# A change to a kernel

A Trainium2 kernel in raw Bass. Each change is traced through the code before it is run; then its result is given, and at the end why.

## The inputs

From the reference program:

~~~python
kernel_name = 'mk_gnn_preln_d4_gnn_r8_3ec969'
~~~

The reference program's inputs, by name, type and shape:

~~~text
x: float32 [12500, 32]
src: int32 [200000]
dst: int32 [200000]
edge_attr_32: float32 [200000, 32]
L0_gnn_W: float32 [64, 32]
L0_gnn_b: float32 [32]
L1_gnn_lin0_w: float32 [32, 32]
L1_gnn_lin0_b: float32 [32]
L1_gnn_en1_w: float32 [128, 32]
L1_gnn_en1_b: float32 [128]
L1_gnn_en2_w: float32 [1024, 128]
L1_gnn_en2_b: float32 [1024]
L1_gnn_conv_bias: float32 [32]
L1_gnn_gru_wih: float32 [96, 32]
L1_gnn_gru_whh: float32 [96, 32]
L1_gnn_gru_bih: float32 [96]
L1_gnn_gru_bhh: float32 [96]
L2_gnn_eps: float32 [1]
~~~

## The kernel

This version passes the check below. Parts that the changes do not touch are left out, as marked.

~~~python
import concourse.bass as bass
from concourse import mybir
from contextlib import ExitStack
N, E, D, KF, STEPS = 12500, 200000, 32, 128, 6
EDGES = 128
W = 12
GT = 10
SL = W * GT
T_REAL = -(-E // EDGES)
G = -(-T_REAL // GT)
T = G * GT
RB = -(-T // 128)
MAXP = -(-EDGES // W)
P = 125
NB = N // P
NC2 = NB + 2
ZROW = G * SL
PAD_DST = 1 << 20
WIN = 128
EPS = 1e-5
def bass_gnn(nc, x, srcg, src_t, dst_t, dst_rows, ef_e, ef_t, w0, b0, lin0, lin0_b, en1, en1_b,
             en2, en2_b, conv_b, wih, whh, bih, bhh, eps, out):
    f32, i32 = mybir.dt.float32, mybir.dt.int32
    ALU, ACT, AX = mybir.AluOpType, mybir.ActivationFunctionType, mybir.AxisListType
    with ExitStack() as ctx:
        def sb(name, shape, dt=f32):
            return ctx.enter_context(nc.sbuf_tensor(name, shape, dt))
        def sem(name):
            return ctx.enter_context(nc.semaphore(name))
        def dram(name, shape, dt=f32):
            return nc.dram_tensor(name, shape, dt, kind="Internal").ap()
        feat = dram("feat", (N, D))
        slots33 = dram("slots33", (ZROW + 1, D + 1))
        slots32 = dram("slots32", (ZROW + 1, D))
        ehid = dram("ehid", (G, 128, GT * KF))
        rowtab = dram("rowtab", (RB * 128, 2 * EDGES))
        slotnode = dram("slotnode", (MAXP, (G + 1) * SL))
        slotnode0 = dram("slotnode0", (1, T * W))
        nodesum = dram("nodesum", (N + WIN, D))
        nodew = dram("nodew", (N + WIN, 2))
        homes = dram("homes", (MAXP, P, NB), i32)
        ident = sb("ident", [128, 128])
        iota_w = sb("iota_w", [128, W])
        rank_t = sb("rank_t", [128, T])
        w_t = sb("w_t", [128, T])
        xcur = sb("xcur", [P, NB, D])
        hcur = sb("hcur", [P, NB, D])
        agg = sb("agg", [P, NB, D])
        aggw = sb("aggw", [P, NB, 2])
        dstrel_t = sb("dstrel_t", [128, T])
        gsel = sb("gsel", [128, G, 2])
        gbase_i = sb("gbase_i", [1, G], i32)
        iota_n = sb("iota_n", [128, WIN])
        dense = sb("dense", [1, 1], i32)
        gat = sb("gat", [P, NB, D + 1])
        tmp = sb("tmp", [P, NB, D])
        home = sb("home", [P, NB], i32)
        cnt = sb("cnt", [P, NB])
        dis = sb("dis", [P, NB])
        mean = sb("mean", [P, NB])
        rstd = sb("rstd", [P, NB])
        eps_sb = sb("eps_sb", [P, 1])
        ln_eps = sb("ln_eps", [P, 1])
        w2 = sb("w2", [128, D, D])
        b2x4 = sb("b2x4", [4 * D, D])
        last_tile = sb("last_tile", [SL, SL])
        npass = sb("npass", [1, 1], i32)
        pool_tick = sb("pool_tick", [1, 4])
        zrow = sb("zrow", [1, 256])
        bd_a = sb("bd_a", [128, 4 * D])
        bd_b = sb("bd_b", [128, 4 * D])
        bd_lin = sb("bd_lin", [128, 4 * D])
        bd_ih = sb("bd_ih", [128, 4 * 3 * D])
        bd_hh = sb("bd_hh", [128, 4 * 3 * D])
        bias0 = sb("bias0", [P, D])
        bias_lin = sb("bias_lin", [P, D])
        bias_conv = sb("bias_conv", [4 * D, 1])
        bias_ih = sb("bias_ih", [P, 3 * D])
        bias_hh = sb("bias_hh", [P, 3 * D])
        ps = [ctx.enter_context(nc.psum_tensor(f"bank{k}", [128, 512], f32)) for k in range(8)]
        def wait(eng, s, v):
            if not isinstance(v, int) or v > 0:
                eng.wait_ge(s, v)
        def close(sems, gathers=()):
            for s in gathers:
                nc.gpsimd.dma_reset(range(s.num, s.num + 1))
                nc.gpsimd.sem_clear(s)
            for s in sems:
                nc.gpsimd.sem_clear(s)
            nc.all_engine_barrier()
        class Chain:
            def __init__(self, eng, s):
                self.eng, self.s, self.n = eng, s, 0
            def __call__(self, ins):
                ins.then_inc(self.s, 1)
                self.n += 1
                self.eng.wait_ge(self.s, self.n)
        with ExitStack() as ph:
            def sbp(name, shape, dt=f32):
                return ph.enter_context(nc.sbuf_tensor(name, shape, dt))
            drow_i = sbp("drow_i", [128, RB, EDGES], i32)
            fnode = sbp("fnode", [128, RB, EDGES])
            rank = sbp("rank", [128, RB, EDGES])
            slotn = sbp("slotn", [128, RB, W])
            junk = sbp("junk", [128, EDGES])
            junks = sbp("junks", [128, 4, EDGES])
            t0n = sbp("t0n", [P, NC2])
            c1 = sbp("c1", [P, NC2])
            d1 = sbp("d1", [P, NC2])
            idx1 = sbp("idx1", [P, NC2], i32)
            nodeid = sbp("nodeid", [P, NC2])
            rp = sbp("rp", [P, NC2])
            rr = sbp("rr", [P, NB])
            crosses = sbp("crosses", [P, NB])
            f_a = sbp("f_a", [P, NB])
            f_b = sbp("f_b", [P, NB])
            f_c = sbp("f_c", [P, NB])
            fint = sbp("fint", [P, NB], i32)
            s_in, s_zero, s_pool, s_ch, s_rk, s_tr, s_rt, s_done = [
                sem(n) for n in ("inputs_in", "zeroed", "pool_made", "dve_chain", "ranks_ready",
                                 "rank_transposed", "row_table_written", "setup_stored")]
            s_fb, s_t1, s_g1, s_u1, s_ev = [sem(n) for n in (
                "firsts_in", "tile_of_node", "tile_row_in", "tile_row_used", "rank_evacuated")]
            s_bd = sem("diagonals_in")
            lastspan = sbp("lastspan", [1, 1])
            maxshift = sbp("maxshift", [1, 1])
            sub = ExitStack()
            drow = sub.enter_context(nc.sbuf_tensor("drow", [128, RB, EDGES], f32))
            first = sub.enter_context(nc.sbuf_tensor("first", [128, RB, EDGES], f32))
            fdst = sub.enter_context(nc.sbuf_tensor("fdst", [128, RB, EDGES], f32))
            tcol_i = sub.enter_context(nc.sbuf_tensor("tcol_i", [128, 2, T], i32))
            tbc_i = sub.enter_context(nc.sbuf_tensor("tbc_i", [128, T], i32))
            base = sub.enter_context(nc.sbuf_tensor("base", [128, G], f32))
            shift = sub.enter_context(nc.sbuf_tensor("shift", [128, G], f32))
            part = sub.enter_context(nc.sbuf_tensor("part", [128, 1], f32))
            with nc.Block() as block:
                @block.sync
                def _(sp):
                    sp.dma_start(drow_i[:, :, :], dst_rows.rearrange("(r p) e -> p r e", p=128)).then_inc(s_in, 16)
                    sp.dma_start(tcol_i[:, 0, :], src_t[:, :]).then_inc(s_in, 16)
                    sp.dma_start(tcol_i[:, 1, :], dst_t[:, :]).then_inc(s_in, 16)
                    sp.dma_start(tbc_i[:, :], dst_t[0:1, :].to_broadcast([128, T])).then_inc(s_in, 16)
                    sp.dma_start(xcur[:, :, :], x.rearrange("(p b) d -> p b d", p=P)).then_inc(s_in, 16)
                    for dst, vec in ((bias0, b0), (bias_lin, lin0_b),
                                     (bias_ih, bih), (bias_hh, bhh), (eps_sb, eps)):
                        sp.dma_start(dst[:, :], vec[None, :].to_broadcast([P, vec.shape[0]])).then_inc(s_in, 16)
                    sp.dma_start(w2[:, :, :].rearrange("k i o -> k (i o)"), en2[:, :]).then_inc(s_in, 16)
                    for c in range(4):
                        sp.dma_start(b2x4[D * c:D * c + D, :], en2_b.rearrange("(i o) -> i o", o=D)).then_inc(s_in, 16)
                        sp.dma_start(bias_conv[D * c:D * c + D, :], conv_b.rearrange("(i o) -> i o", o=1)).then_inc(s_in, 16)
                    sp.wait_ge(s_zero, 5)
                    for j in range(4):
                        rows = slice(D * j, D * j + D)
                        for bd, w_in in ((bd_a, w0[0:D, :]), (bd_b, w0[D:2 * D, :]), (bd_lin, lin0)):
                            sp.dma_start(bd[rows, D * j:D * j + D], w_in).then_inc(s_bd, 16)
                        for bd, w_in in ((bd_ih, wih), (bd_hh, whh)):
                            sp.dma_start(bd[rows, 2 * D * j:2 * D * j + 2 * D], w_in[:, 0:2 * D]).then_inc(s_bd, 16)
                            sp.dma_start(bd[rows, 8 * D + D * j:8 * D + D * j + D], w_in[:, 2 * D:3 * D]).then_inc(s_bd, 16)
                    sp.wait_ge(s_rk, 1)
                    rt = rowtab.rearrange("(r p) (h e) -> p r h e", p=128, h=2)
                    sp.dma_start(rt[:, :, 0, :], drow[:, :, :]).then_inc(s_rt, 16)
                    sp.dma_start(rt[:, :, 1, :], fdst[:, :, :]).then_inc(s_rt, 16)
                    sp.wait_ge(s_zero, 6)
                    sp.dma_start(slots33[ZROW:ZROW + 1, :], zrow[0:1, 0:D + 1]).then_inc(s_done, 16)
                    sp.dma_start(slots32[ZROW:ZROW + 1, :], zrow[0:1, 0:D]).then_inc(s_done, 16)
                    sp.wait_ge(s_rt, 32)
                    sp.wait_ge(s_done, 32)
                    sp.wait_ge(s_bd, 16 * 28)
                @block.gpsimd
                def _(pool):
                    pool.memset(ident[:, :], 0.0).then_inc(s_pool, 1)
                    pool.memset(last_tile[:, :], 1.0).then_inc(s_pool, 1)
                    pool.memset(pool_tick[:, :], 0.0).then_inc(s_pool, 1)
                    pool.iota(iota_w[:, :], [[1, W]], base=0, channel_multiplier=0,
                              allow_small_or_imprecise_dtypes=True).then_inc(s_pool, 1)
                    pool.iota(nodeid[:, :], [[1, NC2]], base=0, channel_multiplier=NB,
                              allow_small_or_imprecise_dtypes=True).then_inc(s_pool, 1)
                    pool.iota(iota_n[:, :], [[1, WIN]], base=0, channel_multiplier=0,
                              allow_small_or_imprecise_dtypes=True).then_inc(s_pool, 1)
                    pool.iota(part[:, :], [[0, 1]], base=0, channel_multiplier=1,
                              allow_small_or_imprecise_dtypes=True).then_inc(s_pool, 1)
                    pool.wait_ge(s_pool, 7)
                    pool.affine_select(out=ident[:, :], in_=ident[:, :], compare_op=ALU.not_equal, fill=1.0,
                                       base=0, pattern=[[-1, 128]], channel_multiplier=1).then_inc(s_pool, 1)
                    pool.affine_select(out=last_tile[:, :], in_=last_tile[:, :], compare_op=ALU.is_ge, fill=0.0,
                                       base=-(SL - W), pattern=[[0, SL]], channel_multiplier=1).then_inc(s_pool, 1)
                    pool.wait_ge(s_pool, 9)
                @block.vector
                def _(dve):
                    link = Chain(dve, s_ch)
                    for t in (bd_a, bd_b, bd_lin, bd_ih, bd_hh):
                        dve.memset(t[:, :], 0.0).then_inc(s_zero, 1)
                    dve.memset(zrow[:, :], 0.0).then_inc(s_zero, 1)
                    dve.memset(ln_eps[:, :], EPS)
                    dve.memset(first[:, :, 0:1], 0.0)
                    link(dve.memset(junk[:, :], 1.0))
                    dve.wait_ge(s_in, 16 * 19)
                    dve.tensor_tensor(w_t[:, :], tcol_i[:, 0, :], tcol_i[:, 1, :], ALU.not_equal)
                    link(dve.tensor_copy(drow[:, :, :], drow_i[:, :, :]))
                    link(dve.tensor_tensor(first[:, :, 1:EDGES], drow[:, :, 1:EDGES], drow[:, :, 0:EDGES - 1],
                                           ALU.not_equal))
                    for r in range(RB):
                        last = dve.tensor_tensor_scan(rank[:, r, :], junk[:, :], first[:, r, :], 0.0, ALU.mult, ALU.add)
                    link(last)
                    link(dve.tensor_scalar(fdst[:, :, :], drow[:, :, :], float(PAD_DST // 2), -5000.0,
                                           ALU.is_ge, ALU.mult))
                    dve.memset(first[:, :, 0:1], 1.0)
                    link(dve.tensor_tensor(rank[:, :, :], rank[:, :, :], fdst[:, :, :], ALU.add))
                    link(dve.scalar_tensor_tensor(fnode[:, :, :], drow[:, :, :], 1.0, first[:, :, :], ALU.add, ALU.mult))
                    link(dve.tensor_scalar(fdst[:, :, :], first[:, :, :], -float(PAD_DST + 1), float(PAD_DST),
                                           ALU.mult, ALU.add))
                    dve.tensor_tensor(fdst[:, :, :], fdst[:, :, :], fnode[:, :, :], ALU.add).then_inc(s_rk, 1)
                    link(dve.tensor_copy(base[:, :], tbc_i[:, 0:T:GT]))
                    link(dve.memset(base[:, 0:1], 0.0))
                    dve.tensor_copy(gbase_i[:, :], base[0:1, :])
                    dve.tensor_tensor(dstrel_t[:, :].rearrange("p (g j) -> p g j", j=GT),
                                      tcol_i[:, 1, :].rearrange("p (g j) -> p g j", j=GT),
                                      base[:, :, None].to_broadcast([128, G, GT]), ALU.subtract)
                    dve.memset(shift[:, 0:1], -1.0)
                    dve.tensor_scalar(gsel[:, :, 0:1].rearrange("p g o -> p (g o)"), base[:, :], 1.0, None, ALU.add)
                    dve.tensor_scalar(lastspan[:, :], base[0:1, G - 1:G], -1.0, float(N), ALU.mult, ALU.add)
                    link(dve.tensor_tensor(shift[:, 1:G], base[:, 1:G], base[:, 0:G - 1], ALU.subtract))
                    dve.wait_ge(s_pool, 9)
                    dve.tensor_scalar(gsel[:, :, 1:2].rearrange("p g o -> p (g o)"), shift[:, :], part[:, 0:1], None,
                                      ALU.is_equal)
                    link(dve.tensor_reduce(maxshift[:, :], shift[0:1, :], AX.X, ALU.max))
                    for r in range(RB):
                        n = min(128, T - 128 * r)
                        dve.wait_ge(s_tr, r + 1)
                        last = dve.tensor_copy(rank_t[:, 128 * r:128 * r + n], ps[r % 8][:, 0:n])
                        last.then_inc(s_ev, 1)
                    dve.wait_ge(s_ev, RB)
                @block.tensor
                def _(pe):
                    pe.wait_ge(s_pool, 9)
                    pe.wait_ge(s_rk, 1)
                    for r in range(RB):
                        if r >= 8:
                            pe.wait_ge(s_ev, r - 7)
                        pe.transpose(ps[r % 8][:, 0:128], rank[:, r, :], ident[:, :]).then_inc(s_tr, 1)
            sub.close()
            rmax = sbp("rmax", [128, 1])
            rall = sbp("rall", [128, 1])
            thr = sbp("thr", [1, MAXP - 1])
            npf = sbp("npf", [1, 1])
            okf = sbp("okf", [1, 3])
            s_cc, s_rm, s_ra, s_th, s_sz, s_s0 = [sem(n) for n in (
                "dve_chain_2", "rank_max", "rank_max_all", "thresholds", "slot_nodes_0", "slot_nodes_0_written")]
            with nc.Block() as block:
                @block.gpsimd
                def _(pool):
                    pool.iota(thr[:, :], [[W, MAXP - 1]], base=W, channel_multiplier=0,
                              allow_small_or_imprecise_dtypes=True).then_inc(s_th, 1)
                    pool.wait_ge(s_rm, 1)
                    pool.partition_all_reduce(rall[:, :], rmax[:, :], 128, bass.bass_isa.ReduceOp.max).then_inc(s_ra, 1)
                @block.vector
                def _(dve):
                    link = Chain(dve, s_cc)
                    dve.tensor_reduce(rmax[:, :], rank[:, :, :], AX.XY, ALU.max).then_inc(s_rm, 1)
                    for r in range(RB):
                        for w in range(W):
                            last = dve.scalar_tensor_tensor(junks[:, w % 4, :], rank[:, r, :], float(w), fnode[:, r, :],
                                                            ALU.is_equal, ALU.mult, accum_out=slotn[:, r, w:w + 1])
                            if w % 4 == 3:
                                link(last)
                    dve.memset(junks[:, 0, 0:1], 0.0).then_inc(s_sz, 1)
                    dve.wait_ge(s_ra, 1)
                    dve.wait_ge(s_th, 1)
                    link(dve.tensor_scalar(thr[:, :], thr[:, :], rall[0:1, 0:1], 0.0, ALU.is_le, ALU.add,
                                           accum_out=npf[:, :]))
                    link(dve.tensor_scalar(npass[:, :], npf[:, :], 1.0, None, ALU.add))
                    dve.tensor_scalar(okf[:, 0:1], npf[:, :], 0.5, None, ALU.is_lt)
                    dve.tensor_scalar(okf[:, 1:2], maxshift[:, :], WIN - 0.5, None, ALU.is_lt)
                    link(dve.tensor_scalar(okf[:, 2:3], lastspan[:, :], WIN + 0.5, None, ALU.is_lt))
                    link(dve.tensor_tensor(okf[:, 0:1], okf[:, 0:1], okf[:, 1:2], ALU.mult))
                    link(dve.tensor_tensor(okf[:, 0:1], okf[:, 0:1], okf[:, 2:3], ALU.mult))
                    link(dve.tensor_copy(dense[:, :], okf[:, 0:1]))
                @block.sync
                def _(sp):
                    sp.wait_ge(s_sz, 1)
                    for r in range(RB):
                        n = min(128, T - 128 * r)
                        sp.dma_start(slotnode0[0:1, 128 * r * W:(128 * r + n) * W].rearrange("o (t w) -> (o t) w", w=W),
                                     slotn[0:n, r, :]).then_inc(s_s0, 16)
                    sp.wait_ge(s_s0, 16 * RB)
            nc.all_engine_barrier()
            passes = nc.values_load(npass[0:1, 0:1], min_val=1, max_val=MAXP)
            is_dense = nc.values_load(dense[0:1, 0:1], min_val=0, max_val=1)
            tfirst = sbp("tfirst", [P, T])
            tfirst_i = sbp("tfirst_i", [P, T], i32)
            junk2 = sbp("junk2", [P, T])
            rows = sbp("rows", [P, 4, 2 * EDGES])
            junk3 = sbp("junk3", [P, 2, EDGES])
            s_ch2 = sem("dve_chain_search")
            s_row = [sem(f"row_gathered{k}") for k in range(4)]
            s_sn, s_fh, s_ch3, s_pp = [sem(n) for n in ("slot_nodes_ready", "homes_ready", "dve_chain_3", "pass_tables_written")]
            neg = sbp("neg", [1, SL])
            with nc.If(is_dense < 1):
                nc.all_engine_barrier()
                with nc.Block() as block:
                    @block.sync
                    def _(sp):
                        sp.dma_start(tfirst_i[:, :], dst_t[0:1, :].to_broadcast([P, T])).then_inc(s_fb, 16)
                    @block.gpsimd
                    def _(pool):
                        for c in range(NB + 1):
                            if c == 0:
                                pool.wait_ge(s_t1, 1)
                            if c >= 4:
                                pool.wait_ge(s_u1, c - 3)
                            pool.indirect_dma_start(out=rows[:, c % 4, :], out_offset=None, in_=rowtab[:, :],
                                                    in_offset=bass.IndirectOffsetOnAxis(ap=idx1[:, c:c + 1], axis=0)
                                                    ).then_inc(s_row[c % 4], 16)
                    @block.vector
                    def _(dve):
                        link = Chain(dve, s_ch2)
                        dve.memset(d1[:, :], 0.0)
                        dve.wait_ge(s_fb, 16)
                        link(dve.tensor_copy(tfirst[:, :], tfirst_i[:, :]))
                        for c in range(NB + 1):
                            last = dve.tensor_scalar(junk2[:, :], tfirst[:, :], nodeid[:, c:c + 1], 0.0, ALU.is_lt, ALU.add,
                                                     accum_out=t0n[:, c:c + 1])
                            link(last)
                        C = NB + 1
                        link(dve.tensor_scalar(t0n[:, 0:C], t0n[:, 0:C], -1.0, 0.0, ALU.add, ALU.max))
                        dve.tensor_copy(idx1[:, 0:C], t0n[:, 0:C]).then_inc(s_t1, 1)
                        for c in range(C):
                            dve.wait_ge(s_row[c % 4], 16 * (c // 4 + 1))
                            if c >= 1:
                                dve.wait_ge(s_u1, c)
                            link(dve.tensor_scalar(junk3[:, 0, :], rows[:, c % 4, 0:EDGES], nodeid[:, c:c + 1], 0.0,
                                                   ALU.is_lt, ALU.add, accum_out=c1[:, c:c + 1]))
                            dve.tensor_scalar(junk3[:, 1, :], rows[:, c % 4, EDGES:2 * EDGES], nodeid[:, c:c + 1], 0.0,
                                              ALU.is_lt, ALU.add, accum_out=d1[:, c:c + 1]).then_inc(s_u1, 1)
                        dve.wait_ge(s_u1, C)
                        link(dve.scalar_tensor_tensor(rp[:, 0:C], t0n[:, 0:C], float(EDGES), c1[:, 0:C], ALU.mult, ALU.add))
                        link(dve.tensor_tensor(cnt[:, :], rp[:, 1:C], rp[:, 0:NB], ALU.subtract))
                        link(dve.tensor_scalar(f_a[:, :], c1[:, 0:NB], float(EDGES), None, ALU.is_equal))
                        link(dve.tensor_tensor(f_b[:, :], d1[:, 0:NB], f_a[:, :], ALU.mult))
                        dve.tensor_tensor(rr[:, :], d1[:, 0:NB], f_b[:, :], ALU.subtract)
                        link(dve.tensor_tensor(f_c[:, :], t0n[:, 0:NB], f_a[:, :], ALU.add))
                        dve.tensor_tensor(crosses[:, :], t0n[:, 1:C], f_c[:, :], ALU.is_gt)
                        link(dve.tensor_scalar(d1[:, 0:NB], f_c[:, :], float(W), -float(ZROW), ALU.mult, ALU.add))
                        link(dve.tensor_scalar(c1[:, 0:NB], t0n[:, 1:C], float(W), -float(ZROW), ALU.mult, ALU.add))
                        link(dve.tensor_scalar(t0n[:, 0:NB], cnt[:, :], 0.0, None, ALU.is_gt))
                slots_sems = (s_sn, s_fh, s_ch3, s_pp)
                with nc.Fori(0, passes) as p:
                    with nc.Block() as block:
                        @block.vector
                        def _(dve):
                            link = Chain(dve, s_ch3)
                            dve.memset(neg[:, :], -7.0).then_inc(s_sn, 1)
                            for r in range(RB):
                                for w in range(W):
                                    last = dve.scalar_tensor_tensor(junk[:, :], rank[:, r, :], float(w), fnode[:, r, :],
                                                                    ALU.is_equal, ALU.mult,
                                                                    accum_out=slotn[:, r, w:w + 1])
                                    link(last)
                            dve.memset(junk[:, 0:1], 0.0).then_inc(s_sn, 1)
                            link(dve.tensor_scalar(f_a[:, :], rr[:, :], 0.0, None, ALU.is_ge))
                            link(dve.tensor_scalar(f_b[:, :], rr[:, :], float(W), None, ALU.is_lt))
                            link(dve.tensor_tensor(f_a[:, :], f_a[:, :], f_b[:, :], ALU.mult))
                            link(dve.tensor_tensor(f_b[:, :], f_a[:, :], crosses[:, :], ALU.mult))
                            link(dve.tensor_tensor(f_a[:, :], f_a[:, :], f_b[:, :], ALU.subtract))
                            link(dve.tensor_tensor(f_b[:, :], d1[:, 0:NB], rr[:, :], ALU.add))
                            link(dve.tensor_tensor(f_a[:, :], f_a[:, :], f_b[:, :], ALU.mult))
                            link(dve.tensor_tensor(f_b[:, :], crosses[:, :], c1[:, 0:NB], ALU.mult))
                            link(dve.tensor_tensor(f_a[:, :], f_a[:, :], f_b[:, :], ALU.add))
                            link(dve.tensor_tensor(f_a[:, :], f_a[:, :], t0n[:, 0:NB], ALU.mult))
                            link(dve.tensor_scalar(f_a[:, :], f_a[:, :], float(ZROW), None, ALU.add))
                            dve.tensor_copy(fint[:, :], f_a[:, :]).then_inc(s_fh, 1)
                            dve.memset(crosses[:, :], 0.0)
                            link(dve.tensor_scalar(rr[:, :], rr[:, :], -float(W), None, ALU.add))
                            link(dve.tensor_scalar(rank[:, :, :], rank[:, :, :], -float(W), None, ALU.add))
                        @block.sync
                        def _(sp):
                            sp.wait_ge(s_sn, 2)
                            for r in range(RB):
                                n = min(128, T - 128 * r)
                                sp.dma_start(slotnode[bass.ds(p, 1), SL + 128 * r * W:SL + (128 * r + n) * W].rearrange(
                                    "o (t w) -> (o t) w", w=W), slotn[0:n, r, :]).then_inc(s_pp, 16)
                            sp.dma_start(slotnode[bass.ds(p, 1), 0:SL], neg[:, :]).then_inc(s_pp, 16)
                            sp.wait_ge(s_fh, 1)
                            sp.dma_start(homes[bass.ds(p, 1), :, :].rearrange("o q b -> (o q) b"), fint[:, :]).then_inc(s_pp, 16)
                            sp.wait_ge(s_pp, 16 * (RB + 2))
                    close(slots_sems)
        idxb = sb("idxb", [128, 4, GT], i32)
        xg = sb("xg", [128, 4, GT, D])
        wcol = sb("wcol", [128, 2, GT])
        eft = sb("eft", [2 * D + 1, 2, GT // 2 * EDGES])
        en1_bd = sb("en1_bd", [2 * D + 1, 2 * KF])
        ehg = sb("ehg", [128, 2, GT * KF])
        nrow = sb("nrow", [SL, 2, SL])
        ncol = sb("ncol", [SL, 2, 2])
        gs = sb("gs", [128, 2, 1 + WIN])
        rk = sb("rk", [128, 2, GT])
        onehot = sb("onehot", [128, 2, SL])
        same = sb("same", [SL, 2, WIN])
        carry = sb("carry", [SL, 2, SL])
        xm = sb("xm", [128, 4, D * W])
        gb = sb("gb", [128, 2, D, SL])
        sxs = sb("sxs", [D + 1, 2, SL])
        ct = sb("ct", [4 * D, 2, SL])
        ident4 = sb("ident4", [4 * D, D])
        sx4 = sb("sx4", [4 * D, 2, SL])
        cs = sb("cs", [SL, 2, D + 1])
        cp = sb("cp", [WIN, 2, D + 2])
        e_idx = [sem(f"indices_in{r}") for r in range(4)]
        e_ld = [sem(f"group_in{b}") for b in range(2)]
        e_ga = [sem(f"sources_gathered{r}") for r in range(4)]
        e_ef = [sem(f"edge_features_in{b}") for b in range(2)]
        e_hs = [sem(f"hidden_stored{b}") for b in range(2)]
        e_nc = [sem(f"slot_nodes_in{b}") for b in range(2)]
        e_st = [sem(f"slots_stored{b}") for b in range(2)]
        (e_rk, e_oh, e_mat, e_pay, e_xm, e_pt, e_s1, e_g, e_sx, e_s2, e_cs, e_ch, e_cp, e_cz, e_tk, e_hp, e_hr, e_w1, e_cq, e_ct, e_gs) = [sem(n) for n in (
            "ranks_copied", "onehot_ready", "slot_matrices_ready", "payload_ready", "spread_ready", "outer_in_psum",
            "tile_sums_done", "outer_evacuated", "slot_sums_evacuated", "group_in_psum", "group_evacuated",
            "chained_in_psum", "chained_ready", "chain_zeroed", "pool_ticked",
            "hidden_in_psum", "hidden_ready", "en1_in", "transposed_in_psum", "transposed_evacuated", "group_row_copied")]
        edge_sems = (*e_idx, *e_ld, *e_ef, *e_hs, *e_nc, e_hp, e_hr, e_cq, e_ct, e_gs, *e_st, e_rk, e_oh, e_mat, e_pay, e_xm, e_pt, e_s1, e_g, e_sx, e_s2, e_cs,
                     e_ch, e_cp, e_cz, e_tk)
        def edge_phase(kind, p):
            DW = D + 1 if kind == 0 else D
            slots = slots33 if kind == 0 else slots32
            def sweep(eng, step):
                def one(s):
                    step(s, s // 2, s % 2, s // 4, s % 4)
                for s in range(8):
                    one(s)
                with eng.Fori(2, G // 4) as m:
                    for r in range(4):
                        step(m * 4 + r, m * 2 + r // 2, r % 2, m, r)
                for s in range(G // 4 * 4, G + 3):
                    one(s)
            def back(k, n, b):
                return n + (b - k) // 2, (b - k) % 2
            def inside(g):
                return not isinstance(g, int) or 0 <= g < G
            with nc.Block() as block:
                @block.sync
                def _(sp):
                    def indices(g, m, r):
                        wait(sp, e_ga[r], m * (16 * GT))
                        sp.dma_start(idxb[:, r, :], srcg[bass.ds(g, 1), :, :].rearrange("o q t -> (o q) t")
                                     ).then_inc(e_idx[r], 16)
                    def features(g, b):
                        if kind == 0:
                            wait(sp, e_hp, g - 1)
                            sp.dma_start(eft[0:2 * D, b, :], ef_t[bass.ds(g, 1), :, :].rearrange("o q n -> (o q) n")
                                         ).then_inc(e_ef[b], 16)
                        if kind == 1:
                            wait(sp, e_s1, g - 1)
                            sp.dma_start(ehg[:, b, :], ehid[bass.ds(g, 1), :, :].rearrange("o q n -> (o q) n")
                                         ).then_inc(e_ld[b], 16)
                        if kind == 2:
                            wait(sp, e_pay, g - 1)
                            sp.dma_start(ehg[:, b, 0:GT * D], ef_e[bass.ds(g, 1), :, :].rearrange("o q n -> (o q) n")
                                         ).then_inc(e_ld[b], 16)
                    def slot_nodes(g, b):
                        wait(sp, e_mat, g - 1)
                        sp.dma_start(nrow[:, b, :], slotnode[bass.ds(p, 1), bass.ds(g * SL + SL, SL)].to_broadcast([SL, SL])
                                     ).then_inc(e_nc[b], 16)
                        sp.dma_start(ncol[:, b, :], slotnode[bass.ds(p, 1), bass.ds(g * SL, 2 * SL)].rearrange(
                            "o (c a) -> (o a) c", c=2),
                                     allow_slow_non_contiguous=True).then_inc(e_nc[b], 16)
                    def step(s, n, b, m, r):
                        if isinstance(s, int) and s == 0:
                            indices(0, 0, 0)
                        if inside(s + 1):
                            indices(s + 1, m + (r == 3), (r + 1) % 4)
                        if inside(s):
                            features(s, b)
                        if inside(s - 1):
                            slot_nodes(s - 1, 1 - b)
# ... lines 475 to 477 left out
                    def step(g, i, b, m, r):
                        if not inside(g):
                            return
                        wait(pool, e_s1, g - 3)
                        wait(pool, e_idx[r], (m + 1) * 16)
                        wait(pool, e_tk, g - 1)
                        pool.tensor_tensor(pool_tick[0:1, b:b + 1], pool_tick[0:1, 2:3], pool_tick[0:1, 3:4], ALU.add
                                           ).then_inc(e_tk, 1)
                        for j in range(GT):
                            pool.indirect_dma_start(out=xg[:, r, j, 0:D], out_offset=None, in_=feat[:, :],
                                                    in_offset=bass.IndirectOffsetOnAxis(ap=idxb[:, r, j:j + 1], axis=0)
                                                    ).then_inc(e_ga[r], 16)
# ... lines 490 to 497 left out
                    def matrices(g, i, b):
                        wait(dve, e_nc[b], (i + 1) * 32)
                        wait(dve, e_ch, g - 1)
                        dve.tensor_scalar(same[:, b, 0:SL], nrow[:, b, :], ncol[:, b, 1:2], None, ALU.is_equal)
                        dve.scalar_tensor_tensor(carry[:, b, :], nrow[:, b, :], ncol[:, b, 0:1], last_tile[:, :],
                                                 ALU.is_equal, ALU.mult).then_inc(e_mat, 1)
# ... lines 504 to 534 left out
                    def step(s, i, b, m, r):
                        if inside(s):
                            payload(s, i, b, m, r)
                        if inside(s - 2):
                            matrices(s - 2, i - 1, b)
# ... lines 540 to 574 left out
                    def combine(g, b):
                        pe.wait_ge(e_g, g * GT + GT)
                        wait(pe, e_ct, g)
                        for k in range(0, D, 4):
                            for c in range(4):
                                last = pe.matmul(ps[5][D * c:D * c + D, 0:SL], lhsT=w2[:, k + c, :],
                                                 rhs=gb[:, b, k + c, :], start=(k == 0), stop=(k == D - 4))
                        last.then_inc(e_cq, 1)
                    def fold(g, b):
                        pe.wait_ge(e_sx, g + 1)
                        wait(pe, e_cs, g)
                        out_c = ps[6][0:SL, 0:DW]
                        if kind == 1:
                            pe.wait_ge(e_ct, g + 1)
                            pe.matmul(out_c, lhsT=sx4[:, b, :], rhs=b2x4[:, :], start=True, stop=False)
                            last = pe.matmul(out_c, lhsT=ct[:, b, :], rhs=ident4[:, :], start=False, stop=True)
                        else:
                            last = pe.matmul(out_c, lhsT=sxs[0:DW, b, :], rhs=ident[0:DW, 0:DW], start=True, stop=True)
                        last.then_inc(e_s2, 1)
                    def chain(g, b):
                        pe.wait_ge(e_cs, g + 1)
                        pe.wait_ge(e_mat, g + 1)
                        wait(pe, e_cp, g)
                        out_c = ps[7][0:SL, 0:DW]
                        pe.matmul(out_c, lhsT=same[:, b, 0:SL], rhs=cs[:, b, 0:DW], start=True, stop=False)
                        pe.matmul(out_c, lhsT=carry[:, b, :], rhs=cp[0:SL, 1 - b, 0:DW], start=False, stop=True
                                  ).then_inc(e_ch, 1)
                    def hidden(g, i, b):
                        pe.wait_ge(e_ef[b], (i + 1) * 16)
                        wait(pe, e_hr, g)
                        for q in range(GT // 2):
                            last = pe.matmul(ps[q // 2][:, 2 * KF * (q % 2):2 * KF * (q % 2) + 2 * KF],
                                             lhsT=eft[:, b, EDGES * q:EDGES * q + EDGES], rhs=en1_bd[:, :],
                                             start=True, stop=True)
                        last.then_inc(e_hp, 1)
                    def step(s, i, b, m, r):
                        if kind == 0 and inside(s):
                            hidden(s, i, b)
                        if inside(s):
                            tiles(s, i, b, m, r)
                        if kind == 1 and inside(s - 1):
                            combine(s - 1, 1 - b)
                        if inside(s - 2):
                            fold(s - 2, b)
                        if inside(s - 3):
                            chain(s - 3, 1 - b)
# ... lines 621 to 681 left out
        def bring_home(kind, p):
            DW = D + 1 if kind == 0 else D
# ... lines 684 to 686 left out
                def _(sp):
                    sp.dma_start(home[:, :], homes[bass.ds(p, 1), :, :].rearrange("o q b -> (o q) b")).then_inc(n_hm, 16)
                @block.gpsimd
                def _(pool):
                    pool.wait_ge(n_hm, 16)
                    for c in range(NB):
                        pool.indirect_dma_start(out=gat[:, c, 0:DW], out_offset=None, in_=slots[:, :],
                                                in_offset=bass.IndirectOffsetOnAxis(ap=home[:, c:c + 1], axis=0)
                                                ).then_inc(n_ga, 16)
                    pool.wait_ge(n_ga, 16 * NB)
                @block.vector
                def _(dve):
                    dve.tensor_scalar(iota_w[:, :], iota_w[:, :], float(W), None, ALU.add).then_inc(n_ad, 1)
                    dve.wait_ge(n_ga, 16 * NB)
                    dve.tensor_tensor(agg[:, :, :], agg[:, :, :], gat[:, :, 0:D], ALU.add).then_inc(n_ad, 1)
                    if kind == 0:
                        dve.tensor_tensor(aggw[:, :, 0:1], aggw[:, :, 0:1], gat[:, :, D:D + 1], ALU.add).then_inc(n_ad, 1)
                        dve.tensor_copy(aggw[:, :, 1:2], cnt[:, :, None]).then_inc(n_ad, 1)
                    dve.wait_ge(n_ad, 4 if kind == 0 else 2)
            close((n_hm, n_ad), (n_ga,))
        def dense_phase(kind):
            n_st = 32 if kind == 0 else 16
            lag = 3 if kind == 1 else 1
            DW = D + 2 if kind == 0 else D
# ... lines 711 to 715 left out
            def sweep(eng, step):
                def one(s):
                    step(s, s // 2, s % 2, s // 4, s % 4)
                for s in range(8):
                    one(s)
                with eng.Fori(2, G // 4) as m:
                    for r in range(4):
                        step(m * 4 + r, m * 2 + r // 2, r % 2, m, r)
                for s in range(G // 4 * 4, G + lag):
                    one(s)
            def back(k, n, b):
                return n + (b - k) // 2, (b - k) % 2
            def inside(g):
                return not isinstance(g, int) or 0 <= g < G
            def n_tiles(g):
                return T_REAL - GT * (G - 1) if isinstance(g, int) and g == G - 1 else GT
# ... lines 732 to 734 left out
                    def indices(g, m, r):
                        wait(sp, e_ga[r], m * (16 * GT))
                        sp.dma_start(idxb[:, r, :], srcg[bass.ds(g, 1), :, :].rearrange("o q t -> (o q) t")
                                     ).then_inc(e_idx[r], 16)
# ... lines 739 to 751 left out
                    def slot_nodes(g, b):
                        wait(sp, e_mat, g - 1)
                        sp.dma_start(ncol[:, b, 1:2], slotnode0[0:1, bass.ds(g * SL, SL)].rearrange("o (a c) -> (o a) c", c=1)
                                     ).then_inc(e_nc[b], 16)
                    def step(s, n, b, m, r):
                        if isinstance(s, int) and s == 0:
                            indices(0, 0, 0)
                        if inside(s + 1):
                            indices(s + 1, m + (r == 3), (r + 1) % 4)
                        if inside(s):
                            features(s, b)
                        if kind == 1 and inside(s - 1):
                            slot_nodes(s - 1, 1 - b)
# ... lines 765 to 767 left out
                    def step(g, n, b, m, r):
                        if not inside(g):
                            return
                        wait(pool, e_s1, g - 3)
                        wait(pool, e_idx[r], (m + 1) * 16)
                        wait(pool, e_tk, g - 1)
                        pool.tensor_tensor(pool_tick[0:1, b:b + 1], pool_tick[0:1, 2:3], pool_tick[0:1, 3:4], ALU.add
                                           ).then_inc(e_tk, 1)
                        for j in range(n_tiles(g)):
                            pool.indirect_dma_start(out=xe[:, r, j, 0:D], out_offset=None, in_=feat[:, :],
                                                    in_offset=bass.IndirectOffsetOnAxis(ap=idxb[:, r, j:j + 1], axis=0)
                                                    ).then_inc(e_ga[r], 16)
# ... lines 780 to 806 left out
                    def window(g, n, b):
                        wait(dve, e_ch, g - 1)
                        dve.tensor_copy(gs[:, b, 0:2], gsel[:, bass.ds(g, 1), :].rearrange("p g c -> p (g c)")
                                        ).then_inc(e_oh if kind != 1 else e_gs, 1)
                        if kind == 1:
                            wait(dve, e_nc[b], (n + 1) * 16)
                            wait(dve, e_gs, g + 1)
                            dve.tensor_scalar(same[:, b, :], iota_n[0:SL, :], gs[0:SL, b, 0:1], ncol[:, b, 1:2],
                                              ALU.add, ALU.is_equal).then_inc(e_mat, 1)
# ... lines 816 to 838 left out
                    def step(s, n, b, m, r):
                        if kind == 1:
                            if inside(s):
                                spread(s, n, b, m, r)
                            if inside(s - 2):
                                window(s - 2, *back(2, n, b))
                        elif inside(s):
                            window(s, n, b)
                            messages(s, n, b, m, r)
# ... lines 848 to 870 left out
                    def combine(g, b):
                        pe.wait_ge(e_g, g * GT + n_tiles(g))
                        wait(pe, e_ct, g)
                        for k in range(0, D, 4):
                            for c in range(4):
                                last = pe.matmul(ps[5][D * c:D * c + D, 0:SL], lhsT=w2[:, k + c, :],
                                                 rhs=gb[:, b, k + c, :], start=(k == 0), stop=(k == D - 4))
                        last.then_inc(e_cq, 1)
                    def fold(g, b):
                        pe.wait_ge(e_sx, g + 1)
                        wait(pe, e_cs, g)
                        pe.wait_ge(e_ct, g + 1)
                        pe.matmul(ps[6][0:SL, 0:D], lhsT=sx4[:, b, :], rhs=b2x4[:, :], start=True, stop=False)
                        pe.matmul(ps[6][0:SL, 0:D], lhsT=ct[:, b, :], rhs=ident4[:, :], start=False, stop=True
                                  ).then_inc(e_s2, 1)
                    def chain(g, b):
                        pe.wait_ge(e_cs, g + 1)
                        pe.wait_ge(e_mat, g + 1)
                        wait(pe, e_cp, g)
                        pe.matmul(ps[7][:, 0:D], lhsT=same[:, b, :], rhs=cs[:, b, 0:D], start=True, stop=False)
                        pe.matmul(ps[7][:, 0:D], lhsT=gs[:, b, 1:1 + WIN], rhs=cp[:, 1 - b, 0:D], start=False, stop=True
                                  ).then_inc(e_ch, 1)
                    def hidden(g, n, b):
                        pe.wait_ge(e_ef[b], (n + 1) * 16)
                        wait(pe, e_hr, g)
                        for q in range(GT // 2):
                            last = pe.matmul(ps[q // 2][:, 2 * KF * (q % 2):2 * KF * (q % 2) + 2 * KF],
                                             lhsT=eft[:, b, EDGES * q:EDGES * q + EDGES], rhs=en1_bd[:, :],
                                             start=True, stop=True)
                        last.then_inc(e_hp, 1)
                    def sums(g, n, b, m, r):
                        pe.wait_ge(e_mat, g + 1)
                        pe.wait_ge(e_ga[r], m * (16 * GT) + 16 * n_tiles(g))
                        if kind != 0:
                            pe.wait_ge(e_pay, g + 1)
                        wait(pe, e_cp, g - 1)
                        for j in range(n_tiles(g)):
                            last = pe.matmul(ps[4 + 2 * b][:, 0:DW], lhsT=member[:, b, j, :], rhs=xe[:, r, j, :],
                                             start=(j == 0), stop=False)
                        last.then_inc(e_s1, 1)
                    def carry_on(g, b):
                        pe.wait_ge(e_oh, g + 1)
                        wait(pe, e_cp, g)
                        pe.matmul(ps[4 + 2 * b][:, 0:DW], lhsT=gs[:, b, 1:1 + WIN], rhs=cp[:, 1 - b, 0:DW],
                                  start=False, stop=True).then_inc(e_ch, 1)
# ... lines 916 to 994 left out
                def _(sp):
                    sp.dma_start(agg[:, :, :], nodesum[0:N, :].rearrange("(p b) d -> p b d", p=P)).then_inc(n_hm, 16)
                    if kind == 0:
                        sp.dma_start(aggw[:, :, :], nodew[0:N, :].rearrange("(p b) d -> p b d", p=P)).then_inc(n_hm, 16)
                    sp.wait_ge(n_hm, 32 if kind == 0 else 16)
# ... lines 1000 to 1009 left out
                    def _(dve):
                        dve.memset(agg[:, :, :], 0.0)
                        dve.memset(aggw[:, :, :], 0.0)
                        dve.tensor_copy(iw0[:, :], iota_w[:, 0:1]).then_inc(n_ad, 1)
                        dve.wait_ge(n_ad, 1)
                        dve.tensor_scalar(iota_w[:, :], iota_w[:, :], iw0[:, 0:1], None, ALU.subtract).then_inc(n_ad, 1)
                        dve.wait_ge(n_ad, 2)
# ... lines 1017 to 1025 left out
        QB = NB // 4
        Fl = "p b d -> p (b d)"
        def rows_of(t, q):
            return t[:, 4 * q:4 * q + 4, :].rearrange(Fl)
        def out_bank(q):
            return ps[2 + q % 6]
# ... lines 1032 to 1066 left out
        def bcast_d(t):
            return t[:, :, None].to_broadcast([P, NB, D])
        def bcast_b(t):
            return t[:, None, :].to_broadcast([P, NB, D])
        def norm(dve, link, n_act):
            link(dve.tensor_reduce(mean[:, :], xcur[:, :, :], AX.X, ALU.add))
            link(dve.tensor_scalar(mean[:, :], mean[:, :], 1.0 / D, None, ALU.mult))
            link(dve.tensor_tensor(hcur[:, :, :], xcur[:, :, :], bcast_d(mean), ALU.subtract))
            link(dve.tensor_tensor(tmp[:, :, :], hcur[:, :, :], hcur[:, :, :], ALU.mult))
            dve.tensor_reduce(rstd[:, :], tmp[:, :, :], AX.X, ALU.add).then_inc(m_pw, 1)
            dve.wait_ge(m_ac, n_act)
            link(dve.reciprocal(rstd[:, :], rstd[:, :]))
            link(dve.tensor_tensor(hcur[:, :, :], hcur[:, :, :], bcast_d(rstd), ALU.mult))
            link(dve.tensor_scalar(hcur[:, :, :], hcur[:, :, :], 0.0, None, ALU.max))
        def root(act, n):
            act.wait_ge(m_pw, n)
            act.activation(rstd[:, :], rstd[:, :], ACT.Sqrt, bias=ln_eps[:, 0:1], scale=1.0 / D).then_inc(m_ac, 1)
        def store_features(sp, t, n):
            sp.wait_ge(m_st, n)
            sp.dma_start(feat.rearrange("(p b) d -> p b d", p=P), t[:, :, :]).then_inc(m_st, 16)
            sp.wait_ge(m_st, 16 + n)
        with nc.Block() as block:
            @block.vector
            def _(dve):
                link = Chain(dve, m_ch)
                dve.memset(en1_bd[:, :], 0.0).then_inc(e_w1, 1)
                for c in range(4):
                    dve.tensor_copy(ident4[D * c:D * c + D, :], ident[D * c:D * c + D, D * c:D * c + D])
                dve.memset(eft[2 * D:2 * D + 1, :, :], 1.0).then_inc(e_w1, 1)
                norm(dve, link, 1)
                dve.memset(mean[:, 0:1], 0.0).then_inc(m_st, 1)
            @block.scalar
            def _(act):
                root(act, 1)
            @block.sync
            def _(sp):
                sp.wait_ge(e_w1, 2)
                for j in range(2):
                    sp.dma_start(en1_bd[D * j:D * j + D, KF * j:KF * j + KF], en1[:, :]).then_inc(e_w1, 16)
                    sp.dma_start(en1_bd[2 * D:2 * D + 1, KF * j:KF * j + KF], en1_b[None, :]).then_inc(e_w1, 16)
                store_features(sp, hcur, 1)
# ... lines 1108 to 1126 left out
            def scalars(act, q):
                if q < QB:
                    return
                act.activation(dis[:, :], dis[:, :], ACT.Sqrt).then_inc(m_ac, 1)
                root(act, 1)
# ... lines 1132 to 1136 left out
            def _(dve):
                link = Chain(dve, m_ch)
                dve.reciprocal(dis[:, :], dis[:, :]).then_inc(m_ra, 1)
                dve.tensor_tensor(bias_ih[:, 0:2 * D], bias_ih[:, 0:2 * D], bias_hh[:, 0:2 * D], ALU.add)
                for q in range(QB):
                    dve.wait_ge(m_mm, q + 1)
                    dve.tensor_tensor(tmp[:, 4 * q:4 * q + 4, :],
                                      out_bank(q)[0:P, 0:4 * D].rearrange("p (b d) -> p b d", d=D),
                                      bias_lin[:, None, :].to_broadcast([P, 4, D]), ALU.add).then_inc(m_mc, 1)
                dve.wait_ge(m_mc, QB)
                dve.tensor_scalar(hcur[:, :, :], tmp[:, :, :], 0.0, None, ALU.max).then_inc(m_st, 1)
            @block.sync
            def _(sp):
                store_features(sp, hcur, 1)
# ... lines 1151 to 1153 left out
        RZ = gview[:, 0:NB * 2 * D].rearrange("p (b c d) -> p b c d", c=2, d=D)
        inn = gat
        hn = sb("hn", [P, NB, D])
        CHUNKS = 5
        CQ = QB // CHUNKS
        m_ta, m_up, m_fs = [sem(n) for n in ("candidates_ready", "update_chain", "chunk_stored")]
        def chunk(c):
            return slice(4 * CQ * c, 4 * CQ * c + 4 * CQ)
# ... lines 1162 to 1179 left out
                    def candidate_in(c):
                        bs = chunk(c)
                        dve.wait_ge(m_mc, CQ * c + CQ)
                        dve.wait_ge(m_ac, c + 1)
                        dve.tensor_tensor(hn[:, bs, :], RZ[:, bs, 0, :], hn[:, bs, :], ALU.mult).then_inc(m_ch, 1)
                        dve.wait_ge(m_ch, c + 1)
                        dve.tensor_tensor(hn[:, bs, :], hn[:, bs, :], inn[:, bs, 0:D], ALU.add).then_inc(m_pw, 1)
                    def update(c):
                        bs = chunk(c)
                        dve.wait_ge(m_ta, c + 1)
                        dve.tensor_tensor(tmp[:, bs, :], hcur[:, bs, :], hn[:, bs, :], ALU.subtract).then_inc(m_up, 1)
                        dve.wait_ge(m_up, 2 * c + 1)
                        dve.tensor_tensor(tmp[:, bs, :], tmp[:, bs, :], RZ[:, bs, 1, :], ALU.mult).then_inc(m_up, 1)
                        dve.wait_ge(m_up, 2 * c + 2)
                        dve.tensor_tensor(hcur[:, bs, :], tmp[:, bs, :], hn[:, bs, :], ALU.add).then_inc(m_st, 1)
# ... lines 1195 to 1202 left out
                def _(sp):
                    rows = feat.rearrange("(p b) d -> p b d", p=P)
                    for c in range(CHUNKS):
                        sp.wait_ge(m_st, c + 1)
                        sp.dma_start(rows[:, chunk(c), :], hcur[:, chunk(c), :]).then_inc(m_fs, 16)
                    sp.wait_ge(m_fs, 16 * CHUNKS)
                def gate_functions(act, q):
                    for c in range(CHUNKS):
                        if q == min(CQ * c + CQ + 2, QB):
                            act.wait_ge(m_mc, CQ * c + CQ)
                            act.activation(RZ[:, chunk(c), :, :].rearrange("p b c d -> p (b c d)"),
                                           RZ[:, chunk(c), :, :].rearrange("p b c d -> p (b c d)"), ACT.Sigmoid
                                           ).then_inc(m_ac, 1)
                    for c in range(CHUNKS):
                        if q == min(CQ * c + 2 * CQ + 2, QB):
                            act.wait_ge(m_pw, c + 1)
                            act.activation(hn[:, chunk(c), :], hn[:, chunk(c), :], ACT.Tanh).then_inc(m_ta, 1)
# ... lines 1220 to 1226 left out
            def _(dve):
                link = Chain(dve, m_ch)
                link(dve.tensor_tensor(xcur[:, :, :], xcur[:, :, :], hcur[:, :, :], ALU.add))
                link(dve.tensor_scalar(eps_sb[:, :], eps_sb[:, :], 1.0, None, ALU.add))
                norm(dve, link, 1)
                dve.memset(mean[:, 0:1], 0.0).then_inc(m_st, 1)
            @block.scalar
            def _(act):
                root(act, 1)
            @block.sync
            def _(sp):
                store_features(sp, hcur, 1)
# ... lines 1239 to 1242 left out
            def _(dve):
                link = Chain(dve, m_ch)
                link(dve.scalar_tensor_tensor(tmp[:, :, :], hcur[:, :, :], eps_sb[:, 0:1], agg[:, :, 0:D],
                                              ALU.mult, ALU.add))
                link(dve.tensor_tensor(xcur[:, :, :], xcur[:, :, :], tmp[:, :, :], ALU.add))
                norm(dve, link, 1)
                dve.tensor_tensor(hcur[:, :, :], hcur[:, :, :], bcast_d(dis), ALU.mult).then_inc(m_st, 1)
            @block.scalar
            def _(act):
                root(act, 1)
            @block.sync
            def _(sp):
                store_features(sp, hcur, 1)
# ... lines 1256 to 1259 left out
            def _(dve):
                link = Chain(dve, m_ch)
                link(dve.tensor_tensor(tmp[:, :, :], agg[:, :, 0:D], hcur[:, :, :], ALU.add))
                link(dve.tensor_tensor(tmp[:, :, :], tmp[:, :, :], bcast_d(dis), ALU.mult))
                dve.tensor_tensor(xcur[:, :, :], xcur[:, :, :], tmp[:, :, :], ALU.add).then_inc(m_st, 1)
            @block.sync
            def _(sp):
                sp.wait_ge(m_st, 1)
                sp.dma_start(out.rearrange("(p b) d -> p b d", p=P), xcur[:, :, :]).then_inc(m_st, 16)
                sp.wait_ge(m_st, 17)
def kernel(x, src, dst, edge_attr_32, L0_gnn_W, L0_gnn_b, L1_gnn_lin0_w, L1_gnn_lin0_b, L1_gnn_en1_w, L1_gnn_en1_b,
# ... lines 1271 to 1295 left out
    for name, a in ins:
        a = np.ascontiguousarray(a)
        arrays[f"in_{name}"] = a
        args.append(nc.dram_tensor(f"in_{name}", a.shape, mybir.dt.from_np(a.dtype), kind="ExternalInput").ap())
    args.append(nc.dram_tensor("out_0", (N, D), mybir.dt.float32, kind="ExternalOutput").ap())
# ... lines 1301 to 1303 left out
~~~

## The check

Each version is built for the chip and then run in the instruction-level simulator with its race detector on. The run must end, and the outputs must be finite and agree with the reference within bounds. A version can fail by a data race, a semaphore race, a deadlock, NaN or inf, wrong values, a read of memory that it has not written, or a refusal by the build. The simulator fills memory that was never written with NaN and refuses most reads of bytes that still belong to an earlier tile.

## Change 1, to the kernel above

~~~diff
--- before.py
+++ after.py
@@ -3,7 +3,7 @@
 from contextlib import ExitStack
 N, E, D, KF, STEPS = 12500, 200000, 32, 128, 6
 EDGES = 128
-W = 12
+W = 10
 GT = 10
 SL = W * GT
 T_REAL = -(-E // EDGES)
@@ -261,7 +261,7 @@
                         for w in range(W):
                             last = dve.scalar_tensor_tensor(junks[:, w % 4, :], rank[:, r, :], float(w), fnode[:, r, :],
                                                             ALU.is_equal, ALU.mult, accum_out=slotn[:, r, w:w + 1])
-                            if w % 4 == 3:
+                            if w % 4 == 3 or w == W - 1:
                                 link(last)
                     dve.memset(junks[:, 0, 0:1], 0.0).then_inc(s_sz, 1)
                     dve.wait_ge(s_ra, 1)
~~~

### Trace

1. Hunk one sets `W` from 12 to 10. Derived values: SL 120 to 100, MAXP 11 to 13, ZROW 18840 to 15700. T_REAL=1563, G=157, T=1570 and RB=13 stay. Hunk two adds `or w == W - 1` to the link on slotn and junks, semaphore s_cc.

2. Does the first slotn loop still order its scratch? For each r the links fall at w=3, 7 and 9. At w=8 junks[0] is written and at w=9 junks[1]; the link at 9 waits before r+1 writes junks[0] again. Within w=4..7 the four scratch rows differ. With the old condition alone, r would end on an unlinked w=9 and r+1 would reuse junks[0] and junks[1] unordered. The added term closes that. The link at w=9 also stands in front of `dve.memset(junks[:, 0, 0:1], 0.0).then_inc(s_sz, 1)`, so sync reads finished slotn. The Trainium skill's PSUM page calls the VectorE queue strict FIFO, so w=8 lies behind w=9's increment.

3. Do the DRAM extents match? slotnode0 has T*W=15700 columns; r=12 has n=1570-1536=34 and ends at (1536+34)*10=15700. slotnode has 158*100=15800; the writes cover 0..99 with neg and 100..15799. The last `ncol` read at g=156 takes 15600..15799, all written. No hole.

4. Does the smaller W lose nodes? `thr` holds 10,20,..,120, twelve values, and npass is 1 plus those not above the maximal rank. With mean degree 16, a 128-edge tile holds about nine destinations. For random destinations, eleven among 1563 tiles are very likely, though the input generator is not shown. Rank 10 then gives npass=2, okf[0]=0 and dense=0, so `nc.If(is_dense < 1)` runs. The nodes are not dropped; a second pass takes them. The fallback must therefore be traced.

5. Search block: rows has four slots; the gather for c=4 waits s_u1>=1, and each row has its own semaphore. `t0n`, `c1` and `d1` become homes at W=10: c1 holds 10*t-15700, and ZROW is added later. Node ids and row positions up to 200000 are exact in fp32. `rr` reads d1 before the link on f_c, which precedes the overwrite of d1; `crosses` reads t0n before the linked d1 and c1 writes. Ordered.

6. Pass loop, p=0: every slotn instruction is linked, so the single junk row is safe for any W. s_sn reaches 2 and sync stores 13 pieces, neg, then fint; it waits 16*15=240. `close(slots_sems)` clears and meets a barrier, so p=1 restarts with the same static counts. rank and rr drop by 10 and rank 10 becomes slot 0.

7. Could a node crossing tiles with first-tile rank 10 be counted wrongly? In pass 0 `crosses` sends home to slot 0 of its last tile, collecting the later tiles. `dve.memset(crosses[:, :], 0.0)` then lets pass 1 use rr=0 in the first tile, collecting the rest. Both are added to agg. bring_home adds 10 to iota_w, in step with the unshifted rank_t; later `iw0` restores it.

8. Matrices: last_tile keeps partitions with p-90>=0, the last ten slots. `chain` uses K=M=100 with start=True first; the partial quadrant 96..127 is written only to 99 and read to `0:SL`. combine writes four 32-partition strips of 100 columns, inside a bank. Outputs fit.

9. Do views over shrunken buffers still fit? `RZ = gview[:, 0:NB*2*D]` needs 6400 elements. If gview is gb, 2*32*100 is exactly 6400; its definition is left out. In dense_phase the definition of `xe` is left out too: kind 0 needs 10*34=340 per slot, while xm now offers 320 where it had 384. Whether xe lies on xm is not shown, so this stays an open risk, not a finding.

10. The left out bodies of spread, outer and tiles hold W-dependent slices; nothing printed contradicts W=10. Since D*W falls to 320, the 512-column bank limit is no closer.

11. No printed fault remains. The riskiest access is the reuse of junks[0] at the start of each r, closed by `if w % 4 == 3 or w == W - 1:`. The two-pass fallback is consistent in the printed code. The forecast is a pass, weakened by unseen views sized from W and by the newly used branch.

Verdict before the run: it passes the check (chance of passing: 66 in 100).

### Result

The version passed the check.

## Why change 1 passed

A near version failed with a data race:

~~~text
RaceCondition: Single-core race (core 0)
WRITE(junks) without proper synchronization with prior op WRITE(junks) which is DVE instruction #64, but this WRITE is only synchronized with DVE instructions through #63.
Prior Instruction I-264 : DVE TensorScalarPtr wait:S[dve_chain_2]>=2 out=[dt.float32@junks_set:[[512, 128], [1, 128]], dt.float32@slotn_set+8:[[130, 128], [1, 1]]] in=[dt.float32@rank_set:[[1664, 128], [1, 128]], 8, dt.float32@fnode_set:[[1664, 128], [1, 128]]] op0=AluOpType.is_equal reverse0=False op1=AluOpType.mult reverse1=False apply_transpose=False is_tensor_scalar_addr=False is_scalar_tensor_tensor=True is_tensor_tensor_scan=False negate_second_output=False 
[cut]
~~~

From that version to this one:

~~~diff
--- before.py
+++ after.py
@@ -262,5 +262,5 @@
                             last = dve.scalar_tensor_tensor(junks[:, w % 4, :], rank[:, r, :], float(w), fnode[:, r, :],
                                                             ALU.is_equal, ALU.mult, accum_out=slotn[:, r, w:w + 1])
-                            if w % 4 == 3:
+                            if w % 4 == 3 or w == W - 1:
                                 link(last)
                     dve.memset(junks[:, 0, 0:1], 0.0).then_inc(s_sz, 1)
~~~

The riskiest place is the scratch row reuse in the second block: `junks[:, w % 4, :]` is written by every `scalar_tensor_tensor`, and only a `link` makes the vector engine wait on its own earlier writes. With `W = 12` the links fell at w=3, 7 and 11, so each r ended on one; `w % 4 == 3` sufficed because 12 is a multiple of 4. With `W = 10` they fall at 3 and 7, leaving w=8 (row 0) and w=9 (row 1) unlinked. `or w == W - 1` adds the link at w=9, before r+1 rewrites those rows.

The near version lacks just that term. Its message names prior instruction I-264, DVE #64, scalar 8, output `slotn_set+8`, wait `dve_chain_2>=2`: this is r=0, w=8, after two links. The later write is covered only through #63, which is w=7. The message does not print that write; it is likely r=1, w=0, the next to use row 0.

The deciding rule is in the message: on VectorE, a rewrite of bytes that the same engine wrote earlier needs proper synchronization with that prior write. The VectorE page says a DRAIN does not make a same-engine read-after-write safe; it gives no such finding for write-after-write. `junks` is never read, so harm on a chip from this pair is not shown (not run).

The trace in hindsight. The forecast was right. Step 2 decided it: it derived the links at 3, 7 and 9, and named the reuse of rows 0 and 1 that the near version's message confirms for row 0.



Step 4 guessed the drawn graph when it called a rank of 10 very likely, and the pass does not print which branch ran. Steps 9 and 10 rested on left-out lines. The pass settles, for this simulator run, that the unseen views built on `gview` and `xe` gave no error on the path taken. It does not settle the two-pass fallback unless that branch ran.

To carry over. When a loop bound changes and a wait is placed by a modulus, as `w % 4 == 3` here, list the trips after the last wait and check that the next outer trip does not rewrite their scratch rows unordered.
